# A change to a kernel

A Trainium2 kernel in Tile for eight cores. Each change is traced through the code before it is run; then its result is given, and at the end why.

## The inputs

The reference program's inputs, by name, type and shape, before any split over the cores:

~~~text
x: bfloat16 [32, 512, 512]
adj: bfloat16 [32, 512, 512]
L0_gnn_Wq: bfloat16 [512, 512]
L0_gnn_bq: bfloat16 [512]
L0_gnn_Wk: bfloat16 [512, 512]
L0_gnn_bk: bfloat16 [512]
L0_gnn_Wv: bfloat16 [512, 512]
L0_gnn_bv: bfloat16 [512]
L0_gnn_Wo: bfloat16 [512, 512]
L0_gnn_bo: bfloat16 [512]
L0_gnn_gamma: bfloat16 [512]
L0_gnn_beta: bfloat16 [512]
L1_gnn_fc_w: bfloat16 [512, 512]
L1_gnn_fc_b: bfloat16 [512]
L1_gnn_q_w: bfloat16 [1, 512]
L1_gnn_q_b: bfloat16 [1]
L1_gnn_k_w: bfloat16 [1, 512]
L1_gnn_k_b: bfloat16 [1]
~~~

## The kernel

This version passes the check below.

~~~python
import concourse.bass as bass
import concourse.tile as tile
from concourse import mybir
from concourse.libnrt import PhysicalAddress, get_dma_mask_from_physical
from concourse.masks import make_identity
from concourse.replica_groups import logical_to_physical_core_id
F32 = mybir.dt.float32
BF = mybir.dt.bfloat16
AF = mybir.ActivationFunctionType
ALU = mybir.AluOpType
PSUM = bass.MemoryType.PSUM
NB, N, D, H, DK = 4, 512, 512, 8, 64
LN_EPS, ADJ_MIN, NEG, SLOPE = 1e-5, 1e-8, 1e9, 0.01
CORE = ("core_a", "core_b", "hbm")
def input_shard_spec():
    return {"x": (CORE, None, None), "adj": (CORE, None, None)}
def kernel(tc, ins, outs):
    nc = tc.nc
    out = outs[0]
    recv = [nc.dram_tensor(f"recv{i}", [8, 128, D], BF) for i in range(4 * NB)]
    with (
        tc.sbuf_pool(name="const", bufs=1) as cp,
        tc.sbuf_pool(name="wnat", bufs=5) as wnp,
        tc.sbuf_pool(name="io", bufs=2) as iop,
        tc.sbuf_pool(name="l0", bufs=2) as l0,
        tc.sbuf_pool(name="l1", bufs=1) as l1,
        tc.sbuf_pool(name="ep", bufs=2) as ep,
        tc.sbuf_pool(name="mm", bufs=2) as mmp,
        tc.sbuf_pool(name="small", bufs=2) as sp,
        tc.tile_pool(name="psqk", bufs=2, space=PSUM) as psqk,
        tc.tile_pool(name="pspv", bufs=1, space=PSUM) as pspv,
        tc.tile_pool(name="psmp", bufs=2, space=PSUM) as psmp,
        tc.tile_pool(name="psmj", bufs=1, space=PSUM) as psmj,
        tc.collective(replica_groups=[list(range(8))], shared_outs=[r[:, :, :] for r in recv], sems=4 * NB) as cc,
    ):
        nc.scalar.preload_act_table_set("natural_log_exp_and_others")
        pid = nc.sync.partition_id()
        warm = cp.tile([128, 512], BF, name="warm")
        nc.vector.memset(warm[:], 0.0)
        wps = psqk.tile([128, 2, 512], F32, name="qk")
        for _ in range(12):
            nc.tensor.matmul(wps[:, 0, :], warm[:, 0:128], warm[:], start=True, stop=True)
        ident = cp.tile([128, 128], BF, name="ident")
        make_identity(nc, ident[:])
        def load_x(b):
            xs = iop.tile([128, 4, D], BF, name="xs")
            nc.sync.dma_start(out=xs[:], in_=ins["x"][b].rearrange("(t p) d -> p t d", p=128))
            return xs
        def load_a(b):
            aj = iop.tile([128, 4, N], BF, name="aj")
            nc.sync.dma_start(out=aj[:], in_=ins["adj"][b].rearrange("(t p) d -> p t d", p=128))
            return aj
        def load_w(name):
            w = wnp.tile([128, 4, D], BF, name="wnat")
            nc.sync.dma_start(out=w[:], in_=ins[name][:, :].rearrange("(t p) d -> p t d", p=128))
            return w
        def col_bias(src, name):
            t = cp.tile([128, 4], BF, name="cb_" + name)
            nc.sync.dma_start(out=t[:], in_=src.rearrange("(t p) -> p t", p=128))
            return t
        def row_bc(src, name):
            t = cp.tile([128, src.shape[0]], BF, name="rb_" + name)
            nc.sync.dma_start(out=t[:], in_=src.unsqueeze(0).broadcast_to([128, src.shape[0]]))
            return t
        def tr_chunk(pool, src, dst, j2, post=None):
            ps = pool.tile([128, 2, 512], BF, name="ps")
            for jj in range(2):
                for i in range(4):
                    j = 2 * j2 + jj
                    nc.tensor.transpose(ps[:, jj, i * 128:(i + 1) * 128], src[:, i, j * 128:(j + 1) * 128], ident[:])
            o = dst[:, 2 * j2:2 * j2 + 2, :]
            if post is None:
                nc.vector.tensor_copy(o, ps[:])
            else:
                post(o, ps[:], 2 * j2)
        def mm4(ps, lhs, rhs):
            for c in range(4):
                nc.tensor.matmul(ps, lhs(c), rhs(c), start=c == 0, stop=c == 3)
        wT = {}
        C = {}
        B = [dict() for _ in range(NB)]
        def prep_w(pool, key, w, post=None):
            t = cp.tile([128, 4, D], BF, name="T_" + key)
            wT[key] = t
            for j2 in range(2):
                tr_chunk(pool, w, t, j2, post)
                yield
        def proj(b, pool):
            s = B[b]
            s["xT"] = l0.tile([128, 4, N], BF, name="xT")
            for j2 in range(2):
                tr_chunk(pool, s["xs"], s["xT"], j2)
                yield
            s["qT"] = l0.tile([128, 4, N], BF, name="qT")
            s["kT"] = l0.tile([128, 4, N], BF, name="kT")
            s["V"] = V = l0.tile([128, 4, H, DK + 1], BF, name="V")
            nc.gpsimd.memset(V[:, :, :, DK:DK + 1], 1.0)
            s["ajT"] = l0.tile([128, 4, N], BF, name="ajT")
            def qk(o):
                for (w, dst, bias) in (("q", s["qT"], C["bq8"]), ("k", s["kT"], C["bkf"])):
                    ps = pool.tile([128, 512], F32, name="ps")
                    mm4(ps[:], lambda c: wT[w][:, c, o * 128:(o + 1) * 128], lambda c: s["xT"][:, c, :])
                    nc.scalar.activation(dst[:, o, :], ps[:], AF.Identity, bias=bias[:, o:o + 1])
                    yield
            yield from qk(0)
            for j2 in range(2):
                tr_chunk(pool, s["aj"], s["ajT"], j2, post=lambda o, i, j: nc.vector.tensor_scalar_max(o, i, ADJ_MIN))
                yield
            for t in range(4):
                ps = pool.tile([128, 512], F32, name="ps")
                mm4(ps[:], lambda c: s["xT"][:, c, t * 128:(t + 1) * 128], lambda c: wT["v"][:, c, :])
                nc.scalar.copy(V[:, t, :, 0:DK], ps[:].rearrange("p (h d) -> p h d", h=H))
                yield
            for o in range(1, 4):
                yield from qk(o)
        def attention(b):
            s = B[b]
            s["O"] = O = l0.tile([128, 4, D], BF, name="O")
            rall = sp.tile([128, H, 4], F32, name="rall")
            def pvs(hp, E):
                for e in range(2):
                    h = 2 * hp + e
                    pv = pspv.tile([128, 4, DK + 1], F32, name="pv")
                    for qt in range(4):
                        for kt in range(4):
                            nc.tensor.matmul(pv[:, qt, :], E[:, kt, e, qt * 128:(qt + 1) * 128], s["V"][:, kt, h, :], start=kt == 0, stop=kt == 3)
                        if qt == 1:
                            yield
                    nc.vector.reciprocal(rall[:, h, :], pv[:, :, DK])
                    nc.vector.tensor_tensor(O[:, :, h * DK:(h + 1) * DK], pv[:, :, 0:DK],
                                            rall[:, h, :].unsqueeze(2).broadcast_to([128, 4, DK]), ALU.mult)
                    yield
            prev = iter(())
            for hp in range(4):
                E = ep.tile([128, 4, 2, N], BF, name="E")
                for kt in range(4):
                    ps = psqk.tile([128, 2, 512], F32, name="qk")
                    for e in range(2):
                        r = slice(64 * e, 64 * e + 64)
                        nc.tensor.matmul(ps[:, e, :], s["kT"][r, hp, kt * 128:(kt + 1) * 128], s["qT"][r, hp, :], start=True, stop=True)
                    nc.scalar.activation(E[:, kt], ps[:], AF.Exp)
                    nc.vector.tensor_tensor(E[:, kt], E[:, kt], s["ajT"][:, kt, :].unsqueeze(1).broadcast_to([128, 2, N]), ALU.mult)
                    next(prev, None)
                    yield
                for _ in prev:
                    pass
                prev = pvs(hp, E)
            for _ in prev:
                yield
        def route(src, dst):
            a, d = logical_to_physical_core_id(src), logical_to_physical_core_id(dst)
            return get_dma_mask_from_physical(a, d), d
        def send(dst, src, sem):
            for arm in tc.SwitchCoreId([mybir.EngineType.Pool], n=128):
                rank, base = arm.logical % 8, arm.logical - arm.logical % 8
                mask, d = route(arm.logical, base)
                pa = PhysicalAddress.from_phys(d, node_id=arm.node_id_4)
                cc.remote_dma(dst[rank, :, :], src, remote_sem=sem, pid=pa.pnc, routing_id=pa.rid, dma_engine_mask=mask)
                if rank == 0:
                    inc = sum(bin(route(base + r, base)[0]).count("1") for r in range(8))
                    cc.wait_inc(sem, inc, acquire=[dst[:, :, :]])
        def post(b, pool):
            s = B[b]
            xe = l1.tile([128, 4, D], F32, name="xe")
            nc.gpsimd.tensor_tensor(xe[:], s["xs"][:], C["boe"][:].unsqueeze(1).broadcast_to([128, 4, D]), ALU.add)
            tm = l1.tile([128, 4, N], F32, name="tm")
            nc.gpsimd.tensor_scalar(tm[:], s["aj"][:], -1.0, NEG, ALU.add, ALU.mult)
            OT = l1.tile([128, 4, N], BF, name="OT")
            for j2 in range(2):
                tr_chunk(pool, s["O"], OT, j2)
                yield
            hh = l1.tile([128, 4, D], F32, name="hh")
            st = sp.tile([128, 4, 6], F32, name="st")
            mv = sp.tile([128, 4, 2], F32, name="mv")
            for t in range(4):
                ps = pool.tile([128, 512], F32, name="ps")
                mm4(ps[:], lambda c: OT[:, c, t * 128:(t + 1) * 128], lambda c: wT["o"][:, c, :])
                nc.vector.tensor_tensor(hh[:, t, :], ps[:], xe[:, t, :], ALU.add)
                nc.vector.bn_stats(st[:, t, :], hh[:, t, :])
                nc.vector.bn_aggr(mv[:, t, :], st[:, t, :])
                yield
            pl = pool.tile([128, 4, 4], F32, name="ps")
            for t in range(4):
                for c in range(8):
                    src = OT if c < 4 else s["xT"]
                    nc.tensor.matmul(pl[:, t, :], src[:, c % 4, t * 128:(t + 1) * 128], C["wv"][:, c, :], start=c == 0, stop=c == 7)
            rstd = sp.tile([128, 4], F32, name="rstd")
            nc.vector.tensor_scalar_add(rstd[:], mv[:, :, 1], LN_EPS)
            nc.scalar.activation(rstd[:], rstd[:], AF.Ln)
            nc.scalar.activation(rstd[:], rstd[:], AF.Exp, scale=-0.5)
            nmr = sp.tile([128, 4], F32, name="nmr")
            nc.vector.scalar_tensor_tensor(nmr[:], mv[:, :, 0], -1.0, rstd[:], ALU.mult, ALU.mult)
            qk1 = sp.tile([128, 4, 2], F32, name="qk1")
            nc.vector.tensor_tensor(qk1[:], pl[:, :, 0:2], C["hc"][:].unsqueeze(1).broadcast_to([128, 4, 2]), ALU.add)
            nc.vector.tensor_tensor(qk1[:], pl[:, :, 2:4], qk1[:], ALU.add)
            nc.vector.tensor_tensor(qk1[:], qk1[:], rstd[:].unsqueeze(2).broadcast_to([128, 4, 2]), ALU.mult)
            nc.vector.tensor_tensor(qk1[:], qk1[:], C["cst"][:].unsqueeze(1).broadcast_to([128, 4, 2]), ALU.add)
            kh = sp.tile([128, 2, 4], BF, name="kh")
            nc.vector.tensor_copy(kh[:, 0, :], qk1[:, :, 1])
            nc.vector.tensor_tensor(kh[:, 1, :], qk1[:, :, 1], kh[:, 0, :], ALU.subtract)
            yield
            kb = pool.tile([128, 512], F32, name="ps")
            for t in range(4):
                for i in range(2):
                    nc.tensor.matmul(kb[:, t * 128:(t + 1) * 128], kh[:, i, t:t + 1].broadcast_to([128, 128]), ident[:], start=i == 0, stop=i == 1)
            z = l1.tile([128, 4, D], BF, name="z")
            rs = l1.tile([128, 4, D], BF, name="rs")
            A = l1.tile([128, 4, N], BF, name="A")
            mx = sp.tile([128, 4], F32, name="mx")
            nm = sp.tile([128, 4], F32, name="nm")
            ss = sp.tile([128, 4], F32, name="ss")
            for t in range(4):
                kq = mmp.tile([128, N], F32, name="kq")
                nc.scalar.activation(kq[:], kb[:], AF.Identity, bias=qk1[:, t, 0:1])
                m = mmp.tile([128, N], F32, name="m")
                nc.vector.tensor_tensor_reduce(m[:], kq[:], tm[:, t, :], 1.0, -3.0e38, ALU.add, ALU.max, mx[:, t:t + 1])
                nc.vector.scalar_tensor_tensor(nm[:, t:t + 1], mx[:, t:t + 1], SLOPE, mx[:, t:t + 1], ALU.mult, ALU.max)
                nc.vector.tensor_scalar_mul(nm[:, t:t + 1], nm[:, t:t + 1], -1.0)
                nc.vector.scalar_tensor_tensor(m[:], m[:], SLOPE, m[:], ALU.mult, ALU.max)
                nc.scalar.activation(A[:, t, :], m[:], AF.Exp, bias=nm[:, t:t + 1], accum_out=ss[:, t:t + 1])
                nc.scalar.activation(z[:, t, :], hh[:, t, :], AF.Identity, bias=nmr[:, t:t + 1], scale=rstd[:, t:t + 1])
                nc.gpsimd.tensor_tensor(rs[:, t, :], z[:, t, :], C["gam"][:], ALU.mult)
                nc.gpsimd.tensor_tensor(rs[:, t, :], rs[:, t, :], C["c0"][:], ALU.add)
            rr = sp.tile([128, 4], F32, name="rr")
            nc.vector.reciprocal(rr[:], ss[:])
            yield
            AT = l1.tile([128, 4, N], BF, name="AT")
            for j2 in range(2):
                tr_chunk(pool, A, AT, j2)
                yield
            GT = l1.tile([128, 4, N], BF, name="GT")
            for hc in range(4):
                ps = pool.tile([128, 512], F32, name="ps")
                mm4(ps[:], lambda c: z[:, c, hc * 128:(hc + 1) * 128], lambda c: AT[:, c, :])
                nc.scalar.copy(GT[:, hc, :], ps[:])
                yield
            ob = iop.tile([128, 4, D], BF, name="ob")
            for t in range(4):
                ps = pool.tile([128, 512], F32, name="ps")
                mm4(ps[:], lambda c: GT[:, c, t * 128:(t + 1) * 128], lambda c: wT["f"][:, c, :])
                nc.vector.scalar_tensor_tensor(ob[:, t, :], ps[:], rr[:, t:t + 1], rs[:, t, :], ALU.mult, ALU.add)
                sl = slice(t * 128, (t + 1) * 128)
                sem = cc.sems[4 * b + t]
                send(recv[4 * b + t], ob[:, t, :], sem)
                nc.sync.dma_start(out=out[:, :, :].rearrange("(r b) n d -> r b n d", b=NB)[:, b, sl, :], in_=recv[4 * b + t][:, :, :], cond=pid == 0)
                yield
        def late_prep(pool):
            yield from prep_w(pool, "o", C["won"])
            yield from prep_w(pool, "f0", C["wfn"])
            gcf = cp.tile([128, 4], F32, name="gcf")
            nc.vector.tensor_copy(gcf[:], C["gc"][:])
            wT["f"] = cp.tile([128, 4, D], BF, name="T_f")
            for c in range(4):
                nc.gpsimd.tensor_scalar(wT["f"][:, c, :], wT["f0"][:, c, :], gcf[:, c:c + 1], 0.0, ALU.mult, ALU.add)
            ones = cp.tile([128, 1], BF, name="ones")
            nc.vector.memset(ones[:], 1.0)
            C["boe"] = boe = cp.tile([128, D], F32, name="boe")
            ps = pool.tile([128, 512], F32, name="ps")
            mm4(ps[:], lambda c: C["bv"][:, c:c + 1].broadcast_to([128, 128]), lambda c: wT["o"][:, c, :])
            nc.vector.tensor_tensor(boe[:], ps[:], C["bo"][:], ALU.add)
            yield
            C["c0"] = c0 = cp.tile([128, D], F32, name="c0")
            ps = pool.tile([128, 512], F32, name="ps")
            mm4(ps[:], lambda c: C["btc"][:, c:c + 1].broadcast_to([128, 128]), lambda c: wT["f0"][:, c, :])
            nc.vector.tensor_tensor(c0[:], ps[:], C["fcb"][:], ALU.add)
            nc.vector.tensor_tensor(c0[:], c0[:], C["bet"][:], ALU.add)
            yield
            C["wv"] = wv = cp.tile([128, 8, 4], BF, name="wv")
            C["hc"] = hc = cp.tile([128, 2], F32, name="hc")
            C["cst"] = cst = cp.tile([128, 2], F32, name="cst")
            wgb = wnp.tile([128, 2, D], F32, name="wnat")
            junk = cp.tile([128, D], F32, name="junk")
            msum = cp.tile([128, 2], F32, name="msum")
            tmp1 = cp.tile([128, 2], F32, name="tmp1")
            for i, nm in enumerate(("q", "k")):
                ps = pool.tile([128, 512], F32, name="ps")
                mm4(ps[:], lambda c: C["w1" + nm][:, c:c + 1].broadcast_to([128, 128]), lambda c: C["wfn"][:, c, :])
                w2 = sp.tile([128, D], F32, name="w2")
                nc.scalar.copy(w2[:], ps[:])
                nc.vector.scalar_tensor_tensor(junk[:], w2[:], 1.0, C["bet"][:], ALU.mult, ALU.mult, accum_out=cst[:, i:i + 1])
                nc.vector.scalar_tensor_tensor(wgb[:, i, :], w2[:], 1.0, C["gam"][:], ALU.mult, ALU.mult, accum_out=msum[:, i:i + 1])
                nc.vector.tensor_scalar_mul(msum[:, i:i + 1], msum[:, i:i + 1], 1.0 / D)
                nc.vector.tensor_scalar_sub(wgb[:, i, :], wgb[:, i, :], msum[:, i:i + 1])
                nc.vector.scalar_tensor_tensor(junk[:], C["wr" + nm][:], 1.0, C["fcb"][:], ALU.mult, ALU.mult, accum_out=tmp1[:, i:i + 1])
                nc.vector.tensor_tensor(cst[:, i:i + 1], cst[:, i:i + 1], tmp1[:, i:i + 1], ALU.add)
                nc.vector.tensor_tensor(cst[:, i:i + 1], cst[:, i:i + 1], C["b1" + nm][:], ALU.add)
                nc.vector.scalar_tensor_tensor(junk[:], wgb[:, i, :], 1.0, boe[:], ALU.mult, ALU.mult, accum_out=hc[:, i:i + 1])
                yield
            wgh = wnp.tile([128, 2, 2, D], BF, name="wnat")
            nc.vector.tensor_copy(wgh[:, 0], wgb[:])
            nc.vector.tensor_tensor(wgh[:, 1], wgb[:], wgh[:, 0], ALU.subtract)
            ps = pool.tile([128, 4, 4], F32, name="ps")
            for c in range(4):
                for v in range(4):
                    nc.tensor.matmul(ps[:, c, v:v + 1], wgh[0:1, v // 2, v % 2, c * 128:(c + 1) * 128], ones[0:1, :], start=True, stop=True)
            nc.vector.tensor_copy(wv[:, 4:8, :], ps[:])
            yield
            ps = pool.tile([128, 4, 2], F32, name="ps")
            for c in range(4):
                for n in range(8):
                    o, hl = n // 2, n % 2
                    nc.tensor.matmul(ps[:, c, :], C["won"][:, o, c * 128:(c + 1) * 128], wv[:, 4 + o, 2 * hl:2 * hl + 2], start=n == 0, stop=n == 7)
            nc.vector.tensor_copy(wv[:, 0:4, 0:2], ps[:])
            nc.vector.tensor_tensor(wv[:, 0:4, 2:4], ps[:], wv[:, 0:4, 0:2], ALU.subtract)
            yield
        def interleave(main, fillers):
            fillers = [[g, n, 0, 0.0] for g, n in fillers]
            steps = 20
            for k, _ in enumerate(main):
                for f in fillers:
                    want = (k + 1) * f[1] / steps
                    while f[2] < want:
                        next(f[0], None)
                        f[2] += 1
            for f in fillers:
                for _ in f[0]:
                    pass
        B[0]["xs"] = load_x(0)
        wqn = load_w("L0_gnn_Wq")
        wkn = load_w("L0_gnn_Wk")
        bq = col_bias(ins["L0_gnn_bq"][:], "bq")
        bk = col_bias(ins["L0_gnn_bk"][:], "bk")
        B[0]["aj"] = load_a(0)
        wvn = load_w("L0_gnn_Wv")
        C["bq8"] = cp.tile([128, 4], F32, name="bq8")
        nc.vector.tensor_scalar_mul(C["bq8"][:], bq[:], 0.125)
        C["bkf"] = cp.tile([128, 4], F32, name="bkf")
        nc.vector.tensor_copy(C["bkf"][:], bk[:])
        C["won"] = load_w("L0_gnn_Wo")
        C["wfn"] = load_w("L1_gnn_fc_w")
        C["bv"] = col_bias(ins["L0_gnn_bv"][:], "bv")
        C["gc"] = col_bias(ins["L0_gnn_gamma"][:], "gc")
        C["btc"] = col_bias(ins["L0_gnn_beta"][:], "btc")
        C["bo"] = row_bc(ins["L0_gnn_bo"][:], "bo")
        C["gam"] = row_bc(ins["L0_gnn_gamma"][:], "gam")
        C["bet"] = row_bc(ins["L0_gnn_beta"][:], "bet")
        C["fcb"] = row_bc(ins["L1_gnn_fc_b"][:], "fcb")
        for nm in ("q", "k"):
            C["w1" + nm] = col_bias(ins[f"L1_gnn_{nm}_w"][0], "w1" + nm)
            C["wr" + nm] = row_bc(ins[f"L1_gnn_{nm}_w"][0], "wr" + nm)
            C["b1" + nm] = row_bc(ins[f"L1_gnn_{nm}_b"][:], "b1" + nm)
        p0 = proj(0, psmp)
        next(p0)
        next(p0)
        for _ in prep_w(psmj, "q", wqn, lambda o, i, j: nc.vector.tensor_scalar_mul(o, i, 0.125)):
            pass
        for _ in prep_w(psmj, "k", wkn):
            pass
        for _ in range(4):
            next(p0)
        for _ in prep_w(psmj, "v", wvn):
            pass
        for _ in p0:
            pass
        for b in range(NB):
            fillers = [(late_prep(psmp), 10)] if b == 0 else [(post(b - 1, psmp), 18)]
            if b + 1 < NB:
                B[b + 1]["xs"] = load_x(b + 1)
                B[b + 1]["aj"] = load_a(b + 1)
                fillers.append((proj(b + 1, psmj), 16))
            interleave(attention(b), fillers)
        for _ in post(NB - 1, psmp):
            pass
~~~

## The check

Each version is built for the chip and then run in the instruction-level simulator with its race detector on. The run must end, and the outputs must be finite and agree with the reference within bounds. A version can fail by a data race, a semaphore race, a deadlock, NaN or inf, wrong values, a read of memory that it has not written, or a refusal by the build. The simulator fills memory that was never written with NaN and refuses most reads of bytes that still belong to an earlier tile. Tile gives a tile its slot at its first write; tiles of one tag take their slots in the order in which the code first writes them, while other ready work may be reordered; a deadlock over slots is found when the kernel is built.

## Change 1, to the kernel above

~~~diff
--- before.py
+++ after.py
@@ -20,10 +20,10 @@
     recv = [nc.dram_tensor(f"recv{i}", [8, 128, D], BF) for i in range(4 * NB)]
     with (
         tc.sbuf_pool(name="const", bufs=1) as cp,
-        tc.sbuf_pool(name="wnat", bufs=5) as wnp,
-        tc.sbuf_pool(name="io", bufs=2) as iop,
+        tc.sbuf_pool(name="io", bufs=3) as iop,
         tc.sbuf_pool(name="l0", bufs=2) as l0,
-        tc.sbuf_pool(name="l1", bufs=1) as l1,
+        tc.sbuf_pool(name="l1", bufs=2) as l1,
+        tc.sbuf_pool(name="hp", bufs=1) as hpool,
         tc.sbuf_pool(name="ep", bufs=2) as ep,
         tc.sbuf_pool(name="mm", bufs=2) as mmp,
         tc.sbuf_pool(name="small", bufs=2) as sp,
@@ -50,8 +50,8 @@
             aj = iop.tile([128, 4, N], BF, name="aj")
             nc.sync.dma_start(out=aj[:], in_=ins["adj"][b].rearrange("(t p) d -> p t d", p=128))
             return aj
-        def load_w(name):
-            w = wnp.tile([128, 4, D], BF, name="wnat")
+        def load_w(name, tag):
+            w = l1.tile([128, 4, D], BF, name=tag)
             nc.sync.dma_start(out=w[:], in_=ins[name][:, :].rearrange("(t p) d -> p t d", p=128))
             return w
         def col_bias(src, name):
@@ -115,9 +115,10 @@
                 yield from qk(o)
         def attention(b):
             s = B[b]
-            s["O"] = O = l0.tile([128, 4, D], BF, name="O")
-            rall = sp.tile([128, H, 4], F32, name="rall")
+            s["OT"] = OT = l0.tile([128, 4, N], BF, name="OT")
+            s["r"] = rall = sp.tile([128, H, 4], F32, name="rall")
             def pvs(hp, E):
+                O = l0.tile([128, 4, 128], BF, name="O")
                 for e in range(2):
                     h = 2 * hp + e
                     pv = pspv.tile([128, 4, DK + 1], F32, name="pv")
@@ -127,9 +128,14 @@
                         if qt == 1:
                             yield
                     nc.vector.reciprocal(rall[:, h, :], pv[:, :, DK])
-                    nc.vector.tensor_tensor(O[:, :, h * DK:(h + 1) * DK], pv[:, :, 0:DK],
+                    nc.vector.tensor_tensor(O[:, :, e * DK:(e + 1) * DK], pv[:, :, 0:DK],
                                             rall[:, h, :].unsqueeze(2).broadcast_to([128, 4, DK]), ALU.mult)
                     yield
+                ps = psmj.tile([128, 512], BF, name="ps")
+                for t in range(4):
+                    nc.tensor.transpose(ps[:, t * 128:(t + 1) * 128], O[:, t, :], ident[:])
+                nc.vector.tensor_copy(OT[:, hp, :], ps[:])
+                yield
             prev = iter(())
             for hp in range(4):
                 E = ep.tile([128, 4, 2, N], BF, name="E")
@@ -142,9 +148,9 @@
                     nc.vector.tensor_tensor(E[:, kt], E[:, kt], s["ajT"][:, kt, :].unsqueeze(1).broadcast_to([128, 2, N]), ALU.mult)
                     next(prev, None)
                     yield
-                for _ in prev:
+                old, prev = prev, pvs(hp, E)
+                for _ in old:
                     pass
-                prev = pvs(hp, E)
             for _ in prev:
                 yield
         def route(src, dst):
@@ -159,61 +165,63 @@
                 if rank == 0:
                     inc = sum(bin(route(base + r, base)[0]).count("1") for r in range(8))
                     cc.wait_inc(sem, inc, acquire=[dst[:, :, :]])
-        def post(b, pool):
+        def post_a(b, pool):
             s = B[b]
-            xe = l1.tile([128, 4, D], F32, name="xe")
-            nc.gpsimd.tensor_tensor(xe[:], s["xs"][:], C["boe"][:].unsqueeze(1).broadcast_to([128, 4, D]), ALU.add)
-            tm = l1.tile([128, 4, N], F32, name="tm")
-            nc.gpsimd.tensor_scalar(tm[:], s["aj"][:], -1.0, NEG, ALU.add, ALU.mult)
-            OT = l1.tile([128, 4, N], BF, name="OT")
-            for j2 in range(2):
-                tr_chunk(pool, s["O"], OT, j2)
-                yield
-            hh = l1.tile([128, 4, D], F32, name="hh")
-            st = sp.tile([128, 4, 6], F32, name="st")
-            mv = sp.tile([128, 4, 2], F32, name="mv")
-            for t in range(4):
-                ps = pool.tile([128, 512], F32, name="ps")
-                mm4(ps[:], lambda c: OT[:, c, t * 128:(t + 1) * 128], lambda c: wT["o"][:, c, :])
-                nc.vector.tensor_tensor(hh[:, t, :], ps[:], xe[:, t, :], ALU.add)
-                nc.vector.bn_stats(st[:, t, :], hh[:, t, :])
-                nc.vector.bn_aggr(mv[:, t, :], st[:, t, :])
-                yield
+            OT = s["OT"]
             pl = pool.tile([128, 4, 4], F32, name="ps")
             for t in range(4):
                 for c in range(8):
                     src = OT if c < 4 else s["xT"]
                     nc.tensor.matmul(pl[:, t, :], src[:, c % 4, t * 128:(t + 1) * 128], C["wv"][:, c, :], start=c == 0, stop=c == 7)
+            qk1 = sp.tile([128, 4, 2], F32, name="qk1")
+            nc.vector.tensor_tensor(qk1[:], pl[:, :, 0:2], C["hc"][:].unsqueeze(1).broadcast_to([128, 4, 2]), ALU.add)
+            nc.vector.tensor_tensor(qk1[:], pl[:, :, 2:4], qk1[:], ALU.add)
+            yield
+            hh = hpool.tile([128, 4, D], F32, name="hh")
+            st = sp.tile([128, 4, 6], F32, name="st")
+            mv = sp.tile([128, 4, 2], F32, name="mv")
+            for t in range(4):
+                xe = mmp.tile([128, D], F32, name="xe")
+                nc.gpsimd.tensor_tensor(xe[:], s["xs"][:, t, :], C["boe"][:], ALU.add)
+                ps = pool.tile([128, 512], F32, name="ps")
+                mm4(ps[:], lambda c: OT[:, c, t * 128:(t + 1) * 128], lambda c: wT["o"][:, c, :])
+                nc.vector.tensor_tensor(hh[:, t, :], ps[:], xe[:], ALU.add)
+                nc.vector.bn_stats(st[:, t, :], hh[:, t, :])
+                nc.vector.bn_aggr(mv[:, t, :], st[:, t, :])
+                yield
             rstd = sp.tile([128, 4], F32, name="rstd")
             nc.vector.tensor_scalar_add(rstd[:], mv[:, :, 1], LN_EPS)
             nc.scalar.activation(rstd[:], rstd[:], AF.Ln)
             nc.scalar.activation(rstd[:], rstd[:], AF.Exp, scale=-0.5)
             nmr = sp.tile([128, 4], F32, name="nmr")
-            nc.vector.scalar_tensor_tensor(nmr[:], mv[:, :, 0], -1.0, rstd[:], ALU.mult, ALU.mult)
-            qk1 = sp.tile([128, 4, 2], F32, name="qk1")
-            nc.vector.tensor_tensor(qk1[:], pl[:, :, 0:2], C["hc"][:].unsqueeze(1).broadcast_to([128, 4, 2]), ALU.add)
-            nc.vector.tensor_tensor(qk1[:], pl[:, :, 2:4], qk1[:], ALU.add)
             nc.vector.tensor_tensor(qk1[:], qk1[:], rstd[:].unsqueeze(2).broadcast_to([128, 4, 2]), ALU.mult)
             nc.vector.tensor_tensor(qk1[:], qk1[:], C["cst"][:].unsqueeze(1).broadcast_to([128, 4, 2]), ALU.add)
             kh = sp.tile([128, 2, 4], BF, name="kh")
             nc.vector.tensor_copy(kh[:, 0, :], qk1[:, :, 1])
             nc.vector.tensor_tensor(kh[:, 1, :], qk1[:, :, 1], kh[:, 0, :], ALU.subtract)
+            nc.vector.scalar_tensor_tensor(nmr[:], mv[:, :, 0], -1.0, rstd[:], ALU.mult, ALU.mult)
             yield
             kb = pool.tile([128, 512], F32, name="ps")
             for t in range(4):
                 for i in range(2):
                     nc.tensor.matmul(kb[:, t * 128:(t + 1) * 128], kh[:, i, t:t + 1].broadcast_to([128, 128]), ident[:], start=i == 0, stop=i == 1)
-            z = l1.tile([128, 4, D], BF, name="z")
-            rs = l1.tile([128, 4, D], BF, name="rs")
-            A = l1.tile([128, 4, N], BF, name="A")
+            kbs = hpool.tile([128, N], F32, name="kbs")
+            nc.scalar.copy(kbs[:], kb[:])
+            s["z"] = z = l1.tile([128, 4, D], BF, name="z")
+            s["rs"] = rs = l1.tile([128, 4, D], BF, name="rs")
+            s["A"] = A = l1.tile([128, 4, N], BF, name="A")
             mx = sp.tile([128, 4], F32, name="mx")
             nm = sp.tile([128, 4], F32, name="nm")
             ss = sp.tile([128, 4], F32, name="ss")
-            for t in range(4):
+            s["rr"] = rr = sp.tile([128, 4], F32, name="rr")
+            yield
+            for t in range(4):
+                tm = mmp.tile([128, N], F32, name="tm")
+                nc.gpsimd.tensor_scalar(tm[:], s["aj"][:, t, :], -1.0, NEG, ALU.add, ALU.mult)
                 kq = mmp.tile([128, N], F32, name="kq")
-                nc.scalar.activation(kq[:], kb[:], AF.Identity, bias=qk1[:, t, 0:1])
+                nc.scalar.activation(kq[:], kbs[:], AF.Identity, bias=qk1[:, t, 0:1])
                 m = mmp.tile([128, N], F32, name="m")
-                nc.vector.tensor_tensor_reduce(m[:], kq[:], tm[:, t, :], 1.0, -3.0e38, ALU.add, ALU.max, mx[:, t:t + 1])
+                nc.vector.tensor_tensor_reduce(m[:], kq[:], tm[:], 1.0, -3.0e38, ALU.add, ALU.max, mx[:, t:t + 1])
                 nc.vector.scalar_tensor_tensor(nm[:, t:t + 1], mx[:, t:t + 1], SLOPE, mx[:, t:t + 1], ALU.mult, ALU.max)
                 nc.vector.tensor_scalar_mul(nm[:, t:t + 1], nm[:, t:t + 1], -1.0)
                 nc.vector.scalar_tensor_tensor(m[:], m[:], SLOPE, m[:], ALU.mult, ALU.max)
@@ -221,29 +229,42 @@
                 nc.scalar.activation(z[:, t, :], hh[:, t, :], AF.Identity, bias=nmr[:, t:t + 1], scale=rstd[:, t:t + 1])
                 nc.gpsimd.tensor_tensor(rs[:, t, :], z[:, t, :], C["gam"][:], ALU.mult)
                 nc.gpsimd.tensor_tensor(rs[:, t, :], rs[:, t, :], C["c0"][:], ALU.add)
-            rr = sp.tile([128, 4], F32, name="rr")
-            nc.vector.reciprocal(rr[:], ss[:])
-            yield
-            AT = l1.tile([128, 4, N], BF, name="AT")
-            for j2 in range(2):
-                tr_chunk(pool, A, AT, j2)
-                yield
-            GT = l1.tile([128, 4, N], BF, name="GT")
-            for hc in range(4):
+                nc.vector.reciprocal(rr[:, t:t + 1], ss[:, t:t + 1])
+                yield
+        def post_b(b, pool):
+            s = B[b]
+            z, rs, A, rr = s["z"], s["rs"], s["A"], s["rr"]
+            AT, GT = {}, {}
+            def tr(t):
+                ps = pool.tile([128, 4, 128], BF, name="ps")
+                for c in range(4):
+                    nc.tensor.transpose(ps[:, c, :], A[:, t, c * 128:(c + 1) * 128], ident[:])
+                AT[t] = l0.tile([128, 4, 128], BF, name="AT")
+                nc.vector.tensor_copy(AT[t][:], ps[:])
+            def gt(t):
+                ps = pool.tile([128, 4, 128], F32, name="ps")
+                for hc in range(4):
+                    mm4(ps[:, hc, :], lambda c: z[:, c, hc * 128:(hc + 1) * 128], lambda c: AT[t][:, c, :])
+                GT[t] = l0.tile([128, 4, 128], BF, name="GT")
+                nc.scalar.copy(GT[t][:], ps[:])
+            def fin(t):
                 ps = pool.tile([128, 512], F32, name="ps")
-                mm4(ps[:], lambda c: z[:, c, hc * 128:(hc + 1) * 128], lambda c: AT[:, c, :])
-                nc.scalar.copy(GT[:, hc, :], ps[:])
-                yield
-            ob = iop.tile([128, 4, D], BF, name="ob")
-            for t in range(4):
-                ps = pool.tile([128, 512], F32, name="ps")
-                mm4(ps[:], lambda c: GT[:, c, t * 128:(t + 1) * 128], lambda c: wT["f"][:, c, :])
-                nc.vector.scalar_tensor_tensor(ob[:, t, :], ps[:], rr[:, t:t + 1], rs[:, t, :], ALU.mult, ALU.add)
+                mm4(ps[:], lambda c: GT[t][:, c, :], lambda c: wT["f"][:, c, :])
+                ob = iop.tile([128, D], BF, name="ob")
+                nc.vector.scalar_tensor_tensor(ob[:], ps[:], rr[:, t:t + 1], rs[:, t, :], ALU.mult, ALU.add)
                 sl = slice(t * 128, (t + 1) * 128)
-                sem = cc.sems[4 * b + t]
-                send(recv[4 * b + t], ob[:, t, :], sem)
+                send(recv[4 * b + t], ob[:], cc.sems[4 * b + t])
                 nc.sync.dma_start(out=out[:, :, :].rearrange("(r b) n d -> r b n d", b=NB)[:, b, sl, :], in_=recv[4 * b + t][:, :, :], cond=pid == 0)
-                yield
+            for k in range(6):
+                if k < 4:
+                    tr(k)
+                    yield
+                if 1 <= k <= 4:
+                    gt(k - 1)
+                    yield
+                if k >= 2:
+                    fin(k - 2)
+                    yield
         def late_prep(pool):
             yield from prep_w(pool, "o", C["won"])
             yield from prep_w(pool, "f0", C["wfn"])
@@ -268,14 +289,14 @@
             C["wv"] = wv = cp.tile([128, 8, 4], BF, name="wv")
             C["hc"] = hc = cp.tile([128, 2], F32, name="hc")
             C["cst"] = cst = cp.tile([128, 2], F32, name="cst")
-            wgb = wnp.tile([128, 2, D], F32, name="wnat")
-            junk = cp.tile([128, D], F32, name="junk")
+            wgb = l1.tile([128, 2, D], F32, name="rs")
+            junk = mmp.tile([128, D], F32, name="kq")
             msum = cp.tile([128, 2], F32, name="msum")
             tmp1 = cp.tile([128, 2], F32, name="tmp1")
             for i, nm in enumerate(("q", "k")):
                 ps = pool.tile([128, 512], F32, name="ps")
                 mm4(ps[:], lambda c: C["w1" + nm][:, c:c + 1].broadcast_to([128, 128]), lambda c: C["wfn"][:, c, :])
-                w2 = sp.tile([128, D], F32, name="w2")
+                w2 = mmp.tile([128, D], F32, name="m")
                 nc.scalar.copy(w2[:], ps[:])
                 nc.vector.scalar_tensor_tensor(junk[:], w2[:], 1.0, C["bet"][:], ALU.mult, ALU.mult, accum_out=cst[:, i:i + 1])
                 nc.vector.scalar_tensor_tensor(wgb[:, i, :], w2[:], 1.0, C["gam"][:], ALU.mult, ALU.mult, accum_out=msum[:, i:i + 1])
@@ -286,7 +307,7 @@
                 nc.vector.tensor_tensor(cst[:, i:i + 1], cst[:, i:i + 1], C["b1" + nm][:], ALU.add)
                 nc.vector.scalar_tensor_tensor(junk[:], wgb[:, i, :], 1.0, boe[:], ALU.mult, ALU.mult, accum_out=hc[:, i:i + 1])
                 yield
-            wgh = wnp.tile([128, 2, 2, D], BF, name="wnat")
+            wgh = l1.tile([128, 2, 2, D], BF, name="A")
             nc.vector.tensor_copy(wgh[:, 0], wgb[:])
             nc.vector.tensor_tensor(wgh[:, 1], wgb[:], wgh[:, 0], ALU.subtract)
             ps = pool.tile([128, 4, 4], F32, name="ps")
@@ -303,31 +324,29 @@
             nc.vector.tensor_copy(wv[:, 0:4, 0:2], ps[:])
             nc.vector.tensor_tensor(wv[:, 0:4, 2:4], ps[:], wv[:, 0:4, 0:2], ALU.subtract)
             yield
-        def interleave(main, fillers):
-            fillers = [[g, n, 0, 0.0] for g, n in fillers]
-            steps = 20
+        def interleave(main, fillers, steps=20):
+            fillers = [[g, n, 0] for g, n in fillers]
             for k, _ in enumerate(main):
                 for f in fillers:
-                    want = (k + 1) * f[1] / steps
-                    while f[2] < want:
+                    while f[2] < (k + 1) * f[1] / steps:
                         next(f[0], None)
                         f[2] += 1
             for f in fillers:
                 for _ in f[0]:
                     pass
         B[0]["xs"] = load_x(0)
-        wqn = load_w("L0_gnn_Wq")
-        wkn = load_w("L0_gnn_Wk")
+        wqn = load_w("L0_gnn_Wq", "A")
+        wkn = load_w("L0_gnn_Wk", "A")
         bq = col_bias(ins["L0_gnn_bq"][:], "bq")
         bk = col_bias(ins["L0_gnn_bk"][:], "bk")
         B[0]["aj"] = load_a(0)
-        wvn = load_w("L0_gnn_Wv")
+        wvn = load_w("L0_gnn_Wv", "z")
         C["bq8"] = cp.tile([128, 4], F32, name="bq8")
         nc.vector.tensor_scalar_mul(C["bq8"][:], bq[:], 0.125)
         C["bkf"] = cp.tile([128, 4], F32, name="bkf")
         nc.vector.tensor_copy(C["bkf"][:], bk[:])
-        C["won"] = load_w("L0_gnn_Wo")
-        C["wfn"] = load_w("L1_gnn_fc_w")
+        C["won"] = load_w("L0_gnn_Wo", "z")
+        C["wfn"] = load_w("L1_gnn_fc_w", "rs")
         C["bv"] = col_bias(ins["L0_gnn_bv"][:], "bv")
         C["gc"] = col_bias(ins["L0_gnn_gamma"][:], "gc")
         C["btc"] = col_bias(ins["L0_gnn_beta"][:], "btc")
@@ -339,25 +358,32 @@
             C["w1" + nm] = col_bias(ins[f"L1_gnn_{nm}_w"][0], "w1" + nm)
             C["wr" + nm] = row_bc(ins[f"L1_gnn_{nm}_w"][0], "wr" + nm)
             C["b1" + nm] = row_bc(ins[f"L1_gnn_{nm}_b"][:], "b1" + nm)
-        p0 = proj(0, psmp)
-        next(p0)
-        next(p0)
-        for _ in prep_w(psmj, "q", wqn, lambda o, i, j: nc.vector.tensor_scalar_mul(o, i, 0.125)):
-            pass
-        for _ in prep_w(psmj, "k", wkn):
-            pass
-        for _ in range(4):
+        def load(b):
+            if b < NB:
+                B[b]["xs"] = load_x(b)
+                B[b]["aj"] = load_a(b)
+        def chain(*gens):
+            for g in gens:
+                yield from g
+        with tc.manual_schedule(engines={mybir.EngineType.PE}):
+            p0 = proj(0, psmp)
             next(p0)
-        for _ in prep_w(psmj, "v", wvn):
-            pass
-        for _ in p0:
-            pass
-        for b in range(NB):
-            fillers = [(late_prep(psmp), 10)] if b == 0 else [(post(b - 1, psmp), 18)]
-            if b + 1 < NB:
-                B[b + 1]["xs"] = load_x(b + 1)
-                B[b + 1]["aj"] = load_a(b + 1)
-                fillers.append((proj(b + 1, psmj), 16))
-            interleave(attention(b), fillers)
-        for _ in post(NB - 1, psmp):
-            pass
+            next(p0)
+            for _ in prep_w(psmj, "q", wqn, lambda o, i, j: nc.vector.tensor_scalar_mul(o, i, 0.125)):
+                pass
+            for _ in prep_w(psmj, "k", wkn):
+                pass
+            for _ in range(4):
+                next(p0)
+            for _ in prep_w(psmj, "v", wvn):
+                pass
+            load(1)
+            load(2)
+            interleave(attention(0), [(chain(p0, late_prep(psmp)), 36), (proj(1, psmj), 16)])
+            interleave(attention(1), [(post_a(0, psmp), 11), (proj(2, psmj), 16)])
+            load(3)
+            interleave(attention(2), [(chain(post_b(0, psmp)), 12), (post_a(1, psmp), 11), (proj(3, psmj), 16)])
+            interleave(attention(3), [(chain(post_b(1, psmp)), 12), (post_a(2, psmp), 11)])
+            interleave(post_a(3, psmp), [(post_b(2, psmj), 12)], 11)
+            for _ in post_b(3, psmp):
+                pass
~~~

### Trace

Step 1. The hunks, in order.
- Pools: `wnat` is removed; `io` goes 2→3, `l1` goes 1→2; `hp` (`hpool`, bufs=1) is new.
- `load_w` takes a tag and allocates from `l1` (tags A, z, rs).
- `attention`: `O` becomes [128,4,128] per head pair. `OT` moves into `l0` and is filled through a `psmj` bank. `prev` is swapped before the drain.
- `post` splits into `post_a` and `post_b`: per-t `xe`/`tm`, new `kbs`, per-column `rr`, and per-t `AT`, `GT`, `ob`.
- `late_prep`: `wgb` takes tag rs, `junk` takes kq, `w2` takes m, `wgh` takes A.
- `interleave` gains `steps`.
- Driver: `load`, `chain`, `tc.manual_schedule` for PE, and new filler groupings.

Step 2. Space, bytes per partition.
- `const` is about 36,700: six 4096 weights, six 1024 rows, `boe`, `c0`, `warm` and small tiles.
- `io`: (4096+4096+1024)·3 = 27,648.
- `l0`: five 4096 tiles, `V` 4160, three of 1024, times 2 = 55,424.
- `l1`: 3·4096·2 = 24,576. `hp`: 8192+2048 = 10,240. `ep`: 16,384. `mm`: 4·2048·2 = 16,384. `small`: about 1 KiB.
- The sum is about 188,400, and the Trainium skill's SBUF page leaves about 208 KiB, so it fits by more than 20 KiB.
- PSUM: `psqk` 2×2 banks, `pspv` 1, `psmp` 2, `psmj` 1, which is 8 of 8. `gt`'s [128,4,128] F32 is exactly 2 KiB.

Step 3. Weights in shared tags: can a later tile wait on itself?
- Tag A: `wqn`, `wkn`, `wgh`, A(0), A(1). `wgh` takes `wqn`'s slot; its last reader is `prep_w "q"`, long before. A(0) takes `wkn`'s.
- Tag z: `wvn`, `won`, z(0), z(1). z(1) takes `won`'s slot; the last reader is the final matmul loop of `late_prep`, drained inside the first `interleave`.
- Tag rs: `wfn`, `wgb`, rs(0). rs(0) needs `wfn`, last read in the `w1` matmuls.
- All are 4096 bytes: `wgb` 2·512·4, `wgh` 2·2·512·2. Each release precedes the next first write.

Step 4. Does `attention(0)` read q, k or V before `p0` writes them?
- `proj` has 2+2+2+4+6 = 16 yields. Six run before the loop: xT, qk(0), ajT. V's ones column is memset on the third call.
- With count 36, at k=0 the target is 1.8, so 2 steps run (V t=0,1); k=1 reaches 4 (V done); k=2 reaches 6 (qk(1)); k=3 reaches 8 (qk(2)); k=5 reaches 11 (qk(3) done).
- hp=1 starts at k=4 and first runs `pvs(0,E)` there; V is complete. hp=2 starts at k=8, hp=3 at k=12. Every producer precedes its reader.
- `late_prep` has 10 yields and is finished before `post_a(0)`.

Step 5. `pvs` now yields 5 times. `next(prev, None)` runs four times per head pair, and `for _ in old: pass` runs the transpose tail. The last pair runs through `for _ in prev: yield`. `attention` yields 16+5 = 21 against `steps=20`; the extra trip only calls `next(f[0], None)`, which is harmless. E(hp+2) is first written after `pvs(hp)` is drained, so two E slots suffice.

Step 6. Is `OT` laid out as `wT["o"]` expects? `O[:, t, :]` holds features e·64+d of pair hp. Its transpose gives 128 features by 128 queries, stored at `OT[:, hp, t*128..]`. Feature 128·hp+64·e+d equals h·64+d, so chunk c of `OT` is the old chunk c. All four chunks are written before `post_a` reads `s["OT"]`. The layout is unchanged.

Step 7. `psmj` has one bank shared by `proj` and the transpose tail of `pvs`. Each use allocates, fills and evacuates between two yields, so no two are open together. Under PE program order the next user's matmuls wait only on an evacuation traced earlier.

Step 8. `l0` and `io` rotation.
- xT(2) reuses xT(0), whose last reader is `post_a(0)`'s `pl`. At k=0 of `attention(1)` the fillers run `post_a(0)` (0.55, one step: `pl`) and then `proj(2)` (0.8, one step). The read comes first. In `attention(2)`, `post_a(1)` likewise stands before `proj(3)`.
- qT, kT, V, ajT of batch b are last read in `attention(b)`, before `proj(b+2)`.
- OT(2) is written in `attention(2)`, after `post_a(0)`.
- xs(3), aj(3) are loaded after `post_a(0)` drained, and three slots cover batches 0–2.

Step 9. `post_a` operands.
- `xe[:]` is `xs[:, t, :]` plus `boe` [128,512], and GpSimd touches SBUF only.
- `kbs` is a ScalarE PSUM-to-SBUF copy, which lets `kb`'s bank go before the yields of the t loop.
- `qk1` uses one PSUM input per instruction, so the VectorE limit on the PSUM page is met.
- `rr[:, t:t+1]` follows the `Exp` that fills `ss[:, t:t+1]`.
- hh(b+1), in a single slot, starts after `post_a(b)` has ended.
- The yields are 1+4+1+1+4 = 11, matching the count.

Step 10. `post_b` pipeline: k=0 tr0; k=1 tr1, gt0; k=2 tr2, gt1, fin0; k=3 tr3, gt2, fin1; k=4 gt3, fin2; k=5 fin3. AT(2) needs gt0, done at k=1; AT(3) needs gt1, at k=2; GT(2) needs fin0, at k=2; GT(3) needs fin1, at k=3. Two slots suffice, and there are 12 yields. In `gt`, four groups share a bank but run one after another on disjoint columns; the PSUM page says the start clears bits, not data, so finished groups survive. The contraction runs over keys: z[key,d] with AT[key,q] gives [d,q], and `fin` contracts d with `wT["f"]`. The values match the old formula.

Step 11. A, z, rs, rr of batch b live from `post_a(b)` to `post_b(b)`. In `attention(3)`, `post_a(2)` reuses slots of batch 0, whose `post_b(0)` ended in `attention(2)`. In the last interleave `post_a(3)` reuses batch 1, ended in `attention(3)`, while `post_b(2, psmj)` reads batch 2. No overlap.

Step 12. `send`: `ob` rotates over three slots in 16 uses, so a slot that an older remote DMA reads is rewritten later. `ob` tiles go through the tracked `cc.remote_dma` source as before, and sixteen semaphores are still indexed `4 * b + t`, each used once. Rank 0's wait needs only the other ranks' sends. How the builder combines `SwitchCoreId` with `manual_schedule` is not printed; the latter names only PE, while the switch names only Pool.

Step 13. Weighing. No fault was found: slot reuse, PE order, shapes and space all close. The riskiest new access is xT(2) over xT(0) under fixed PE order, closed by `post_a(0, psmp)` standing before `proj(2, psmj)` in the filler list. The residual doubt is the unseen handling of `manual_schedule` and of remote-DMA source reuse. The forecast is a pass.

Verdict before the run: it passes the check (chance of passing: 83 in 100).

### Result

The version passed the check.

## Why change 1 passed

A near version read memory that it had not written, or went out of bounds:

~~~text
concourse.bass_interp.WorkerFailure: Worker process crashed during simulation: 1 (exit code 1), 2 (exit code 1), 3 (exit code 1), 4 (exit code 1), 5 (exit code 1), 6 (exit code 1), 7 (exit code 1), 8 (exit code 1)
Worker 1 raised RuntimeError: Attempt to read data for sbuf tensor kT_270 (id: 36) accessed memory that's uninitialized
(The other workers' errors are in this exception's `raised`, and on stderr.)
~~~

From that version to this one:

~~~diff
--- before.py
+++ after.py
@@ -380,5 +380,5 @@
             load(1)
             load(2)
-            interleave(attention(0), [(chain(p0, late_prep(psmp)), 20), (proj(1, psmj), 16)])
+            interleave(attention(0), [(chain(p0, late_prep(psmp)), 36), (proj(1, psmj), 16)])
             interleave(attention(1), [(post_a(0, psmp), 11), (proj(2, psmj), 16)])
             load(3)
~~~

The easiest place to break is `attention(0)`, because `p0` is no longer run to its end beforehand; the old driver's `for _ in p0: pass` did that. Six of its 16 steps precede the loop, so four V steps and six `qk(1..3)` steps remain. They must reach head pair hp before trip 4·hp, where its `kT` and `qT` chunk is first read.

`interleave` runs the fillers only after a trip of `attention`. With 36, `while f[2] < (k + 1) * f[1] / steps` gives 2, 4, 6, 8, 9, 11 steps after k=0..5: V is complete after k=1, `qk(1)` after k=2, `qk(2)` after k=3, `qk(3)` after k=5. Head pairs 1, 2 and 3 start at trips 4, 8 and 12.

With 20, one step runs per trip. After k=3 only V is complete. Trip 4 then issues `s["kT"][r, hp, ...]` with hp=1, although that chunk comes in the sixth step, after k=5. The message names `kT_270` as uninitialized, which fits (likely the batch-0 tile, since the only differing line is this one). The deciding rule comes from the code: a generator's writes are traced only when it is advanced, and a tile read before its write has no producer to wait for.

On a chip. No chip run of this version is shown, and a pass in the simulator leaves that open.

The trace in hindsight. The forecast was right. Step 4 decided it: its counts 2, 4, 6, 8 and 11 recount correctly, and the near run shows what lower pacing does.

One false step: step 12 says "Rank 0's wait needs only the other ranks' sends". `for r in range(8)` includes r=0, so the count covers all eight sends, rank 0's own among them; the pass is unaffected.

Step 13 names xT(2) over xT(0) as riskiest, while the near version broke at the access step 4 had closed. Steps 7, 12 and 13 rest partly on unprinted behaviour of `manual_schedule` and of `remote_dma` source tracking; the passing run settles these for this check.

To carry over. When a producer generator is moved into a paced filler, compute the steps completed before each consumer trip, counting that fillers run after the trip, and compare with the step that writes each chunk; a total that merely finishes by the end is not enough.
